# A change to a kernel

A Trainium2 kernel in Tile for eight cores. Each change is traced through the code before it is run; then its result is given, and at the end why.

## The inputs

From the reference program:

~~~python
kernel_name = 'mk_sandwich_d1_jaxref_r8_a65bbf'
~~~

The reference program's inputs, by name, type and shape, before any split over the cores:

~~~text
L0_attn_x: bfloat16 [4, 512, 256]
L0_attn_Wq: bfloat16 [256, 256]
L0_attn_Wk: bfloat16 [256, 256]
L0_attn_Wv: bfloat16 [256, 256]
L0_attn_Wo: bfloat16 [256, 256]
L0_ffn_gate_w: bfloat16 [16, 256]
L0_ffn_expert_gate_up: bfloat16 [16, 352, 256]
L0_ffn_expert_down: bfloat16 [16, 256, 176]
L0_ffn_shared_gate_up: bfloat16 [1408, 256]
L0_ffn_shared_down: bfloat16 [256, 704]
L0_ffn_shared_gate_vec: bfloat16 [1, 256]
~~~

## The kernel

This version passes the check below.

~~~python
import numpy as np
from concourse import mybir
import concourse.bass as bass
F16 = mybir.dt.float16
BF = mybir.dt.bfloat16
F32 = mybir.dt.float32
I32 = mybir.dt.int32
ACT = mybir.ActivationFunctionType
ALU = mybir.AluOpType
EPS = 1e-5
G8 = [list(range(8))]
NT = 28
def input_shard_spec():
    return {
        "L0_attn_x": (("core_a", "core_b"), None, None),
        "L0_ffn_expert_gate_up": (("core_a", "core_b", "hbm"), None, None),
        "L0_ffn_expert_down": (("core_a", "core_b", "hbm"), None, None),
    }
def _constants():
    ident = np.eye(128, dtype=np.float32)
    perm = np.zeros((128, 256), np.float32)
    for hd in range(8):
        for d in range(16):
            perm[16 * hd + d, 32 * hd + d] = 1.0
            if d % 2 == 0:
                perm[16 * hd + d + 1, 32 * hd + 16 + d] = -1.0
            else:
                perm[16 * hd + d - 1, 32 * hd + 16 + d] = 1.0
    r = np.arange(128)
    fold = ((r[:, None] // 32 == r[None, :] // 32) & (r[:, None] % 16 == r[None, :] % 16)).astype(np.float32)
    p88 = np.zeros((128, 88), np.float32)
    for e in range(2):
        for gu in range(2):
            for t in range(22):
                p88[44 * e + 22 * gu + t, 44 * (t // 11) + 22 * e + 11 * gu + t % 11] = 1.0
    c1 = np.concatenate([perm, ident], 1)
    c2 = np.concatenate([fold, p88], 1)
    inv = 10000.0 ** (-np.arange(0, 16, 2, dtype=np.float32) / 16.0)
    ang = np.arange(512, dtype=np.float32)[:, None] * inv[None, :].astype(np.float32)
    cos, sin = np.cos(ang), np.sin(ang)
    tab = np.zeros((128, 512), np.float32)
    for p in range(128):
        d = p % 32
        tab[p] = cos[:, d // 2] if d < 16 else sin[:, (d - 16) // 2]
    by_half = []
    for h in range(2):
        m = (np.arange(128)[:, None] <= 2 * np.arange(64)[None, :] + h).astype(np.float32)
        by_half.append(np.concatenate([tab[:, h::2], m], 1))
    f = np.float16
    return c1.astype(f), c2.astype(f), tab.astype(f), np.stack(by_half).astype(f)
def kernel(tc, ins, outs):
    nc = tc.nc
    ET = mybir.EngineType
    with tc.manual_schedule(engines={ET.PE, ET.Activation, ET.DVE}):
        _body(tc, nc, ins, outs)
def _body(tc, nc, ins, outs):
    c1_np, c2_np, tab_np, hq_np = _constants()
    c1_d = nc.inline_tensor(c1_np, name="c1")
    c2_d = nc.inline_tensor(c2_np, name="c2")
    tab_d = nc.inline_tensor(tab_np, name="rope")
    hq_d = nc.inline_tensor(hq_np, name="rope_half")
    x_d = ins["L0_attn_x"]
    out_d = outs[0]
    with tc.sbuf_pool(name="sb", bufs=1) as sb, tc.sbuf_pool(name="wk", bufs=3) as wk, \
            tc.psum_pool(name="ps", bufs=1) as ps:
        def big(name):
            return ps.tile([128, 2, 512], F32, name=name, tag="big", bufs=3)
        def one(name, tag="one"):
            return ps.tile([128, 512], F32, name=name, tag=tag, bufs=1)
        nc.scalar.preload_act_table_set("natural_log_exp_and_others")
        xt = [sb.tile([128, 2, 256], BF, name="xt%d" % t) for t in range(2)]
        c1 = sb.tile([128, 384], F16, name="c1")
        c2 = sb.tile([128, 216], F16, name="c2")
        tab = sb.tile([128, 512], F16, name="tab")
        wn = {nm: sb.tile([128, 2, 256], BF, name="w" + nm) for nm in ("k", "q", "v", "o")}
        def load_x(t):
            nc.sync.dma_start(out=xt[t][:], in_=x_d[0, 256 * t:256 * t + 256, :].rearrange("(j p) d -> p j d", p=128))
        def load_w(nm, eng):
            eng.dma_start(out=wn[nm][:], in_=ins["L0_attn_W" + nm].rearrange("(b p) i -> p b i", p=128))
        load_x(0)
        nc.scalar.dma_start(out=c1[:], in_=c1_d[:, :])
        load_x(1)
        load_w("q", nc.scalar)
        load_w("k", nc.scalar)
        nc.scalar.dma_start(out=tab[:], in_=tab_d[:, :])
        load_w("v", nc.scalar)
        warm = sb.tile([128, 512], BF, name="warm")
        nc.vector.memset(warm[:], 0.0)
        pid = nc.sync.partition_id()
        h = nc.sync.snap(pid % 2)
        hq = sb.tile([128, 320], F16, name="hq")
        nc.sync.dma_start(out=hq[:], in_=hq_d[bass.ds(h, 1)].rearrange("o p c -> (o p) c"))
        dve_h = nc.vector.snap(nc.vector.partition_id() % 2)
        VA = [sb.tile([128, 2, 16, 17], F16, name="VA%d" % t) for t in range(2)]
        eps = sb.tile([128, 1], F32, name="eps")
        nc.gpsimd.memset(eps[:], EPS)
        nc.gpsimd.dma_start(out=c2[:], in_=c2_d[:, :])
        for t in range(2):
            nc.gpsimd.memset(VA[t][:, :, :, 16:17], 1.0)
        gnat = sb.tile([88, 8, 256], BF, name="gnat")
        snat = sb.tile([88, 2, 256], BF, name="snat")
        dnat = sb.tile([128, 2, 2, 176], BF, name="dnat")
        sdnat = sb.tile([128, 2, 96], BF, name="sdnat")
        xq = sb.tile([128, 2, 256], BF, name="xq")
        gw = sb.tile([17, 256], BF, name="gw")
        nc.sync.dma_start(out=snat[:], in_=ins["L0_ffn_shared_gate_up"].rearrange("(g c q) h -> c q g h", g=2, c=8)[bass.ds(pid, 1)].rearrange("o q g h -> (o q) g h"))
        nc.sync.dma_start(out=sdnat[:, :, 0:88], in_=ins["L0_ffn_shared_down"].rearrange("(hh p) (c q) -> c p hh q", p=128, c=8)[bass.ds(pid, 1)].rearrange("o p hh q -> (o p) hh q"))
        nc.gpsimd.memset(sdnat[:, :, 88:96], 0.0)
        load_w("o", nc.sync)
        nc.sync.dma_start(out=gnat[:], in_=ins["L0_ffn_expert_gate_up"].rearrange("e (q j) h -> (e q) j h", j=8))
        for e in range(2):
            nc.gpsimd.dma_start(out=dnat[:, :, e, :], in_=ins["L0_ffn_expert_down"][e].rearrange("(hh p) i -> p hh i", p=128))
        nc.gpsimd.dma_start(out=gw[0:16, :], in_=ins["L0_ffn_gate_w"][:, :])
        nc.gpsimd.dma_start(out=gw[16:17, :], in_=ins["L0_ffn_shared_gate_vec"][:, :])
        nc.sync.dma_start(out=xq[:], in_=x_d[0].rearrange("(t p g) d -> g p t d", g=2, p=128)[bass.ds(h, 1)].rearrange("o p t d -> (o p) t d"))
        GS = sb.tile([128, 16, 4, 6], BF, name="GS")
        GA = [sb.tile([128, 16, 4, 11], BF, name="GA%d" % i) for i in range(2)]
        D = [sb.tile([128, 256], BF, name="D%d" % i) for i in range(4)]
        nc.gpsimd.memset(GS[:, 8:16, :, 5], 0.0)
        dre = sb.tile([128, 2, 22, 2, 8], BF, name="dre")
        perm = c1[:, 0:256]
        ident = c1[:, 256:384]
        fold = c2[:, 0:128]
        p88 = c2[0:88, 128:216]
        mask = hq[:, 256:320]
        def rsqrt_act(var, n, name):
            lv = wk.tile([128, n], F32, name="lv_" + name)
            nc.scalar.activation(out=lv[:], in_=var, func=ACT.Ln, bias=eps[:, 0:1])
            y = wk.tile([128, n], F32, name="rs_" + name)
            nc.scalar.activation(out=y[:], in_=lv[:], func=ACT.Exp, scale=-0.5)
            return y
        def rsqrt_dve(var, name):
            v = wk.tile([128, 1], F32, name="v_" + name)
            nc.vector.tensor_scalar(out=v[:], in0=var, scalar1=EPS, scalar2=256.0, op0=ALU.add, op1=ALU.mult)
            y = wk.tile([128, 1], F32, name="y_" + name)
            nc.vector.tensor_scalar(out=y[:].bitcast(I32), in0=v[:].bitcast(I32), scalar1=-0.5, scalar2=1597463007.0, op0=ALU.mult, op1=ALU.add)
            for c in (3.0, 12.0):
                a = wk.tile([128, 1], F32, name="a_" + name)
                nc.vector.scalar_tensor_tensor(out=a[:], in0=y[:], scalar=v[:, 0:1], in1=y[:], op0=ALU.mult, op1=ALU.mult)
                y2 = wk.tile([128, 1], F32, name="y2_" + name)
                nc.vector.scalar_tensor_tensor(out=y2[:], in0=a[:], scalar=c, in1=y[:], op0=ALU.subtract, op1=ALU.mult)
                y = y2
            return y
        def stats(src, mv, name):
            bs = wk.tile([128, 6], F32, name="bs_" + name)
            nc.vector.bn_stats(out=bs[:], in_=src)
            nc.vector.bn_aggr(out=mv, in_=bs[:])
        xn = [sb.tile([128, 2, 256], F16, name="xn%d" % t) for t in range(2)]
        xnT = [sb.tile([128, 2, 256], F16, name="xnT%d" % t) for t in range(2)]
        wT = {nm: sb.tile([128, 2, 512], BF, name="wT" + nm) for nm in ("k", "q")}
        wvT = sb.tile([128, 2, 256], BF, name="wvT")
        KT = [sb.tile([128, 4, 256], F16, name="KT%d" % t) for t in range(2)]
        QT = [sb.tile([128, 4, 128], F16, name="QT%d" % t) for t in range(2)]
        mv1 = [sb.tile([128, 2, 2], F32, name="mv1_%d" % t) for t in range(2)]
        rs1 = {}
        def ln1_stats(t):
            bss = []
            for j in range(2):
                bs = wk.tile([128, 6], F32, name="bs_x", tag="bs_x", bufs=4)
                nc.vector.bn_stats(out=bs[:], in_=xt[t][:, j, :])
                bss.append(bs)
            for j, bs in enumerate(bss):
                nc.vector.bn_aggr(out=mv1[t][:, j, :], in_=bs[:])
            rs1[t] = rsqrt_act(mv1[t][:, :, 1], 2, "x%d" % t)
        def ln1_apply(t):
            for j in range(2):
                nc.vector.tensor_scalar(out=xn[t][:, j, :], in0=xt[t][:, j, :], scalar1=mv1[t][:, j, 0:1], scalar2=rs1[t][:, j:j + 1],
                                        op0=ALU.subtract, op1=ALU.mult)
        def x_transpose(t):
            xp = one("xp")
            xpv = xp[:].bitcast(F16)[:, 0:512].rearrange("p (a b) -> p a b", a=2)
            for jj in range(2):
                for hh in range(2):
                    nc.tensor.transpose(xpv[:, hh, 128 * jj:128 * jj + 128], xn[t][:, jj, 128 * hh:128 * hh + 128], ident)
            nc.vector.tensor_copy(xnT[t][:], xpv)
        def w_prep(nm):
            wp = big("wp")
            for ih in range(2):
                for b in range(2):
                    nc.tensor.matmul(wp[:, ih, 256 * b:256 * b + 256], lhsT=wn[nm][:, b, 128 * ih:128 * ih + 128], rhs=perm, start=True, stop=True)
            nc.scalar.copy(wT[nm][:, 0, :], wp[:, 0, :])
            if nm == "q":
                nc.vector.tensor_copy(wT[nm][:, 1, :], wp[:, 1, :])
            else:
                nc.scalar.copy(wT[nm][:, 1, :], wp[:, 1, :])
        def wv_prep():
            wvp = one("wvp", "two")
            wvv = wvp[:].bitcast(F16)
            for b in range(2):
                for ih in range(2):
                    nc.tensor.transpose(wvv[:, 256 * ih + 128 * b:256 * ih + 128 * b + 128], wn["v"][:, b, 128 * ih:128 * ih + 128].bitcast(F16), ident)
            nc.scalar.copy(wvT[:], wvp[:].bitcast(BF)[:, 0:512].rearrange("p (a b) -> p a b", a=2))
        def q_proj(t):
            qp = big("qp")
            for g in range(4):
                for ih in range(2):
                    nc.tensor.matmul(qp[:, g // 2, 256 * (g % 2):256 * (g % 2) + 256], lhsT=wT["q"][:, ih, 128 * g:128 * g + 128],
                                     rhs=xnT[t][:, ih, :], start=(ih == 0), stop=(ih == 1))
            QA = wk.tile([128, 4, 128], F16, name="QA")
            src = qp[:].rearrange("p b (a c g) -> p g (b a) c", a=2, g=2)[:, bass.ds(dve_h, 1)].rearrange("p o a c -> p (o a) c")
            nc.vector.tensor_tensor(out=QA[:], in0=src, in1=hq[:, 128 * t:128 * t + 128].unsqueeze(1).to_broadcast([128, 4, 128]), op=ALU.mult)
            return QA
        def q_fold(t, QA):
            qs = one("qs", "two")
            nc.tensor.matmul(qs[:], lhsT=fold, rhs=QA[:].rearrange("p a b -> p (a b)"), start=True, stop=True)
            nc.scalar.mul(QT[t][:].rearrange("p a b -> p (a b)"), qs[:], 0.25)
        def k_proj(t):
            kp = big("kp")
            for g in range(4):
                for ih in range(2):
                    nc.tensor.matmul(kp[:, g // 2, 256 * (g % 2):256 * (g % 2) + 256], lhsT=wT["k"][:, ih, 128 * g:128 * g + 128],
                                     rhs=xnT[t][:, ih, :], start=(ih == 0), stop=(ih == 1))
            for g in (1, 3):
                nc.vector.tensor_tensor(out=KT[t][:, g - 1:g + 1, :], in0=kp[:, g // 2, :].rearrange("p (a c) -> p a c", a=2),
                                        in1=tab[:, 256 * t:256 * t + 256].unsqueeze(1).to_broadcast([128, 2, 256]), op=ALU.mult)
        def v_proj(t):
            vp = big("vp")[:, 0, :]
            for j in range(2):
                for ih in range(2):
                    nc.tensor.matmul(vp[:, 256 * j:256 * j + 256], lhsT=xnT[t][:, ih, 128 * j:128 * j + 128], rhs=wvT[:, ih, :], start=(ih == 0), stop=(ih == 1))
            nc.scalar.copy(VA[t][:, :, :, 0:16], vp.rearrange("p (j h d) -> p j h d", j=2, d=16))
        def prep_shared():
            sp_ = big("sp_")
            sv, sbv = sp_[:].bitcast(F16), sp_[:].bitcast(BF)
            for hh in range(2):
                for gu in range(2):
                    nc.tensor.transpose(sv[:, 0, 256 * hh + 88 * gu:256 * hh + 88 * gu + 88], snat[:, gu, 128 * hh:128 * hh + 128].bitcast(F16), ident[0:88, 0:88])
                nc.tensor.transpose(sv[0:96, 1, 128 * hh:128 * hh + 128], sdnat[:, hh, :].bitcast(F16), ident)
            yield "P"
            for hh in range(2):
                ssrc = sbv[:, 0, 256 * hh:256 * hh + 176].rearrange("p (g q) -> p g q", g=2)
                nc.vector.tensor_copy(GS[:, :, 2 * hh:2 * hh + 2, 0:5], ssrc[:, :, 0:80].rearrange("p g (m q) -> p q g m", m=5))
                nc.vector.tensor_copy(GS[:, 0:8, 2 * hh:2 * hh + 2, 5], ssrc[:, :, 80:88].rearrange("p g q -> p q g"))
                yield "D"
            nc.vector.tensor_copy(D[3][0:96, :], sbv[0:96, 1, 0:256])
            yield "D"
        def prep_gate_up():
            gps = []
            for hh in range(2):
                gp = one("gp", "two") if hh == 0 else big("gp")[:, 0, :]
                gv = (gp[:] if hh == 0 else gp).bitcast(F16)
                for j in range(8):
                    nc.tensor.transpose(gv[:, 88 * j:88 * j + 88], gnat[:, j, 128 * hh:128 * hh + 128].bitcast(F16), p88)
                gps.append((gp[:] if hh == 0 else gp).bitcast(BF))
                yield "P"
            for grp in range(2):
                for hh in range(2):
                    src = gps[hh][:, 0:704].rearrange("p (j r e c) -> p r e j c", j=8, r=2, e=2)
                    dst = GA[grp][:, :, 2 * hh:2 * hh + 2, :].rearrange("p (e j) g t -> p e j (g t)", e=2)
                    nc.vector.tensor_copy(dst, src[:, grp])
                    yield "D"
        def prep_down():
            for hh in range(2):
                nc.gpsimd.tensor_copy(dre[:, hh], dnat[:, hh].rearrange("p e (t j) -> p t e j", j=8))
            dp = one("dp", "two")
            dv, db = dp[:].bitcast(F16), dp[:].bitcast(BF)
            for gr in range(3):
                n = (128, 128, 96)[gr]
                for hh in range(2):
                    src = dre[:, hh].rearrange("p t e j -> p (t e j)")[:, 128 * gr:128 * gr + n].bitcast(F16)
                    nc.tensor.transpose(dv[0:n, 256 * gr + 128 * hh:256 * gr + 128 * hh + 128], src, ident)
            yield "P"
            for gr in range(3):
                n = (128, 128, 96)[gr]
                nc.vector.tensor_copy(D[gr][0:n, :], db[0:n, 256 * gr:256 * gr + 256])
                yield "D"
        GSall = sb.tile([128, 8 * 16, 4, 6], BF, name="GSall")
        GAall = [sb.tile([128, 8 * 16, 4, 11], BF, name="GAall%d" % i) for i in range(2)]
        DS = sb.tile([128, 6, 256], BF, name="DS")
        DA = sb.tile([128, 8, 256], BF, name="DA")
        DB = sb.tile([128, 8, 256], BF, name="DB")
        DC = sb.tile([128, 6, 256], BF, name="DC")
        def send_weights():
            gpat = "R p c -> S p R c"
            dpat = "R (t p) f -> S (R p) t f"
            def gop(dst, src):
                return (dst[:].rearrange("p (r q) a t -> p r (q a t)", r=8), src[:].rearrange("p q a t -> p (q a t)"), gpat, dst)
            sends = [gop(GSall, GS), (DS[:], D[3][0:96, :], dpat, DS), gop(GAall[0], GA[0]), (DA[:], D[0][:], dpat, DA),
                     gop(GAall[1], GA[1]), (DB[:], D[1][:], dpat, DB), (DC[:], D[2][0:96, :], dpat, DC)]
            with tc.collective(replica_groups=G8, shared_outs=[s[3][:] for s in sends], sems=7) as cc:
                incs = [cc.remote_dma_broadcast_einops(d, s, remote_sem=cc.sems[i], repeat=pat, sizes={"p": 16} if pat is dpat else None) for i, (d, s, pat, _) in enumerate(sends)]
                for i, s in enumerate(sends):
                    cc.wait_inc(cc.sems[i], incs[i], acquire=[s[3][:]])
        def w_gu(t, k, hh):
            if t >= 22:
                return GSall[:, :, 2 * hh + k, t - 22]
            return GAall[t // 11][:, :, 2 * hh + k, t % 11]
        def w_d(t):
            if t >= 22:
                return DS[:, t - 22, :]
            return (DA, DB, DC)[t // 8][:, t % 8, :]
        WoT = sb.tile([128, 2, 256], BF, name="WoT")
        gwT = sb.tile([128, 2, 17], BF, name="gwT")
        def wo_prep():
            op_ = one("op_", "two")
            ov = op_[:].bitcast(F16)
            for b in range(2):
                for hh in range(2):
                    nc.tensor.transpose(ov[:, 256 * hh + 128 * b:256 * hh + 128 * b + 128], wn["o"][:, b, 128 * hh:128 * hh + 128].bitcast(F16), ident)
            for hh in range(2):
                nc.tensor.transpose(ov[:, 512 + 32 * hh:512 + 32 * hh + 17], gw[:, 128 * hh:128 * hh + 128].bitcast(F16), ident[0:17, 0:17])
            ob_ = op_[:].bitcast(BF)
            nc.scalar.copy(WoT[:], ob_[:, 0:512].rearrange("p (a b) -> p a b", a=2))
            nc.scalar.copy(gwT[:], ob_[:, 512:576].rearrange("p (a b) -> p a b", a=2)[:, :, 0:17])
        NB = {0: (128, 64), 1: (128, 128, 128, 64)}
        W = {0: 192, 1: 448}
        def att_scores(t, g):
            res = []
            for pr in range(2):
                sx = big("sx")
                for kb in range(len(NB[t])):
                    n = NB[t][kb]
                    for i in range(2):
                        rows = slice(64 * pr + 32 * i, 64 * pr + 32 * i + 32)
                        nc.tensor.matmul(sx[:, i, 128 * kb:128 * kb + n], lhsT=KT[kb // 2][rows, g, 128 * (kb % 2):128 * (kb % 2) + 128], rhs=QT[t][rows, g, 128 - n:128],
                                         start=True, stop=True, tile_position=(64 * pr + 32 * i, 0))
                px = wk.tile([128, 2, W[t]], BF, name="px%d" % t, tag="px%d" % t, bufs=8)
                nc.scalar.activation(out=px[:], in_=sx[:, :, 0:W[t]], func=ACT.Exp)
                res.append(px)
            return res
        def att_mask(t, pxs):
            for px in pxs:
                vx = px[:, :, W[t] - 192:W[t]].rearrange("p i (a c) -> p i a c", c=64)[:, :, 0:3:2, :]
                nc.vector.tensor_tensor(out=vx, in0=vx, in1=mask.unsqueeze(1).unsqueeze(1).to_broadcast([128, 2, 2, 64]), op=ALU.mult)
        def att_pv(t, g, pxs, po):
            nb = len(NB[t])
            for j in range(4):
                hd = 4 * g + j
                px, i = pxs[j // 2], j % 2
                for kb in range(nb):
                    n = NB[t][kb]
                    nc.tensor.matmul(po[128 - n:128, hd, 0:17], lhsT=px[:, i, 128 * kb:128 * kb + n], rhs=VA[kb // 2][:, kb % 2, hd, :],
                                     start=(kb == 0), stop=(kb == nb - 1), skip_group_check=True, tile_position=(0, 128 - n))
        x1 = [sb.tile([128, 256], F32, name="x1_%d" % t) for t in range(2)]
        x1c = [sb.tile([128, 256], F32, name="x1c_%d" % t) for t in range(2)]
        xn2T = [sb.tile([128, 2, 128], F16, name="xn2T%d" % t) for t in range(2)]
        cwsg = [sb.tile([128, 2, 128], BF, name="cwsg%d" % t) for t in range(2)]
        def rsqrt_steps(var, name, out):
            v = wk.tile([128, 1], F32, name="v_" + name)
            nc.vector.tensor_scalar(out=v[:], in0=var, scalar1=EPS, scalar2=256.0, op0=ALU.add, op1=ALU.mult)
            yield "D"
            y = wk.tile([128, 1], F32, name="y_" + name)
            nc.vector.tensor_scalar(out=y[:].bitcast(I32), in0=v[:].bitcast(I32), scalar1=-0.5, scalar2=1597463007.0, op0=ALU.mult, op1=ALU.add)
            yield "D"
            for c in (3.0, 12.0):
                a = wk.tile([128, 1], F32, name="a_" + name)
                nc.vector.scalar_tensor_tensor(out=a[:], in0=y[:], scalar=v[:, 0:1], in1=y[:], op0=ALU.mult, op1=ALU.mult)
                yield "D"
                y2 = wk.tile([128, 1], F32, name="y2_" + name)
                nc.vector.scalar_tensor_tensor(out=y2[:], in0=a[:], scalar=c, in1=y[:], op0=ALU.subtract, op1=ALU.mult)
                yield "D"
                y = y2
            out.append(y)
        def ln_steps(src, name, out):
            bs = wk.tile([128, 6], F32, name="bs_" + name)
            nc.vector.bn_stats(out=bs[:], in_=src)
            yield "D"
            mv = wk.tile([128, 2], F32, name="mv_" + name)
            nc.vector.bn_aggr(out=mv[:], in_=bs[:])
            yield "D"
            out.append(mv)
            yield from rsqrt_steps(mv[:, 1:2], name, out)
        def mid(t, po, use_exp=False):
            nm = "m%d" % t
            rc = wk.tile([128, 16], F32, name="rc")
            nc.vector.reciprocal(out=rc[:], in_=po[:, :, 16])
            yield "D"
            an = wk.tile([128, 256], F16, name="an")
            nc.vector.tensor_tensor(out=an[:].rearrange("p (h d) -> p h d", d=16), in0=po[:, :, 0:16], in1=rc[:].unsqueeze(2).to_broadcast([128, 16, 16]), op=ALU.mult)
            yield "D"
            tp = one("tp", "two")
            tv = tp[:].bitcast(F16)
            for kk in range(2):
                nc.tensor.transpose(tv[:, 128 * kk:128 * kk + 128], an[:, 128 * kk:128 * kk + 128], ident)
            yield "P"
            aT = wk.tile([128, 256], F16, name="aT")
            nc.vector.tensor_copy(aT[:], tv[:, 0:256])
            yield "D"
            wo = one("wo", "two")
            for kk in range(2):
                nc.tensor.matmul(wo[:, 0:256], lhsT=aT[:, 128 * kk:128 * kk + 128], rhs=WoT[:, kk, :], start=(kk == 0), stop=(kk == 1))
            yield "P"
            o1, o2 = [], []
            yield from ln_steps(wo[:, 0:256], "a" + nm, o1)
            mv, rs = o1
            nc.vector.scalar_tensor_tensor(out=x1[t][:], in0=wo[:, 0:256], scalar=rs[:, 0:1], in1=xq[:, t, :], op0=ALU.mult, op1=ALU.add)
            yield "D"
            yield from ln_steps(x1[t][:], "b" + nm, o2)
            mv2, rs2 = o2
            xn2 = wk.tile([128, 256], F16, name="xn2")
            nc.vector.tensor_scalar(out=xn2[:], in0=x1[t][:], scalar1=mv2[:, 0:1], scalar2=rs2[:, 0:1], op0=ALU.subtract, op1=ALU.mult)
            yield "D"
            tp = one("tp2", "two")
            tv = tp[:].bitcast(F16)
            for kk in range(2):
                nc.tensor.transpose(tv[:, 128 * kk:128 * kk + 128], xn2[:, 128 * kk:128 * kk + 128], ident)
            yield "P"
            nc.vector.tensor_copy(xn2T[t][:], tv[:, 0:256].rearrange("p (a b) -> p a b", a=2))
            yield "X"
            lg = one("lg", "two")
            for kk in range(2):
                nc.tensor.matmul(lg[:, 0:17], lhsT=xn2T[t][:, kk, :], rhs=gwT[:, kk, :], start=(kk == 0), stop=(kk == 1))
            yield "P"
            l = wk.tile([128, 17], F32, name="l")
            nc.vector.tensor_copy(l[:], lg[:, 0:17])
            yield "D"
            m8 = wk.tile([128, 8], F32, name="m8")
            nc.vector.max(out=m8[:], in_=l[:, 0:16])
            ls = wk.tile([128, 17], F32, name="ls")
            nc.vector.tensor_scalar(out=ls[:, 16:17], in0=l[:, 16:17], scalar1=-1.0, scalar2=None, op0=ALU.mult)
            yield "D"
            nc.vector.tensor_scalar(out=ls[:, 0:16], in0=l[:, 0:16], scalar1=m8[:, 0:1], scalar2=None, op0=ALU.subtract)
            e = wk.tile([128, 17], F32, name="e")
            if use_exp:
                nc.scalar.activation(out=e[:], in_=ls[:], func=ACT.Exp)
            else:
                nc.scalar.activation(out=e[:], in_=ls[:], func=ACT.Tanh, scale=0.5)
            m4 = wk.tile([128, 8], F32, name="m4")
            nc.vector.tensor_copy(m4[:, 0:4], m8[:, 0:4])
            nc.vector.memset(m4[:, 4:8], 3.0e38)
            yield "D"
            rl = wk.tile([128, 16], F32, name="rl")
            nc.vector.match_replace(out=rl[:], in_to_replace=m4[:], in_values=l[:, 0:16], imm_value=-3.0e38)
            yield "D"
            sel = wk.tile([128, 16], F32, name="sel")
            nc.vector.tensor_tensor(out=sel[:], in0=rl[:], in1=l[:, 0:16], op=ALU.not_equal)
            yield "D"
            cwx = wk.tile([128, 2, 128], F16, name="cwx")
            sg = wk.tile([128, 1], F32, name="sg")
            if use_exp:
                s1 = wk.tile([128, 1], F32, name="s1")
                nc.vector.tensor_scalar(out=s1[:], in0=e[:, 16:17], scalar1=1.0, scalar2=None, op0=ALU.add)
                yield "D"
                nc.vector.reciprocal(out=sg[:], in_=s1[:])
                ex = e
            else:
                dn = wk.tile([128, 16], F32, name="dn")
                nc.vector.tensor_scalar(out=dn[:], in0=e[:, 0:16], scalar1=-1.0, scalar2=1.0, op0=ALU.mult, op1=ALU.add)
                nc.vector.tensor_scalar(out=sg[:], in0=e[:, 16:17], scalar1=-0.5, scalar2=0.5, op0=ALU.mult, op1=ALU.add)
                yield "D"
                nc.vector.reciprocal(out=dn[:], in_=dn[:])
                yield "D"
                ex = wk.tile([128, 16], F32, name="ex")
                nc.vector.scalar_tensor_tensor(out=ex[:], in0=e[:, 0:16], scalar=1.0, in1=dn[:], op0=ALU.add, op1=ALU.mult)
            yield "D"
            nc.vector.tensor_copy(cwx[:, 1, :], sg[:].to_broadcast([128, 128]))
            w = wk.tile([128, 16], F32, name="w")
            sm = wk.tile([128, 1], F32, name="sm")
            nc.vector.scalar_tensor_tensor(out=w[:], in0=sel[:], scalar=1.0, in1=ex[:, 0:16], op0=ALU.mult, op1=ALU.mult, accum_out=sm[:])
            yield "D"
            rr = wk.tile([128, 1], F32, name="rr")
            nc.vector.reciprocal(out=rr[:], in_=sm[:])
            yield "D"
            nc.vector.tensor_scalar(out=cwx[:, 0, :].rearrange("p (e j) -> p e j", j=8), in0=w[:].unsqueeze(2).to_broadcast([128, 16, 8]), scalar1=rr[:, 0:1], scalar2=None, op0=ALU.mult)
            yield "D"
            cp = one("cp", "two")
            cv = cp[:].bitcast(F16)
            for a in (1, 0):
                nc.tensor.transpose(cv[:, 128 * a:128 * a + 128], cwx[:, a, :], ident)
            yield "P"
            nc.vector.tensor_copy(cwsg[t][:], cv[:, 0:256].rearrange("p (a b) -> p a b", a=2))
            yield "D"
            mr = wk.tile([128, 1], F32, name="mr")
            nc.vector.tensor_tensor(out=mr[:], in0=mv[:, 0:1], in1=rs[:], op=ALU.mult)
            nc.vector.tensor_scalar(out=x1c[t][:], in0=x1[t][:], scalar1=mr[:, 0:1], scalar2=None, op0=ALU.subtract)
            yield "D"
        def adv(gen, n):
            for _ in range(n):
                if next(gen, None) is None:
                    return
        def until(gen, label):
            for got in gen:
                if got == label:
                    return
        quads = [(22, 23, 24, 25), (26, 27, 0, 1)] + [tuple(range(2 + 4 * i, 6 + 4 * i)) for i in range(5)]
        def moe_up(t, qi):
            gu = big("gu")
            for k in range(2):
                for ti, tile in enumerate(quads[qi]):
                    for hh in range(2):
                        nc.tensor.matmul(gu[:, k, 128 * ti:128 * ti + 128], lhsT=w_gu(tile, k, hh), rhs=xn2T[t][:, hh, :], start=(hh == 0), stop=(hh == 1))
            return gu
        def moe_scale(t, qi, ht, h2):
            for (a, b, which) in (((0, 4, 1),), ((0, 2, 1), (2, 4, 0)))[qi] if qi < 2 else ((0, 4, 0),):
                eng = nc.vector if t == 0 and qi < 3 else nc.gpsimd
                eng.tensor_tensor(out=h2[:, a:b, :], in0=ht[:, a:b, :], in1=cwsg[t][:, which, :].unsqueeze(1).to_broadcast([128, b - a, 128]), op=ALU.mult)
        def moe_down(t, qi, h2, y):
            for ti, tile in enumerate(quads[qi]):
                nc.tensor.matmul(y[:, 0:256], lhsT=h2[:, ti, :], rhs=w_d(tile), start=(qi == 0 and ti == 0), stop=(qi == 6 and ti == 3))
        every = [sb.tile([128, 8, 256], BF, name="every%d" % t) for t in range(2)]
        def final(t, y):
            if t == 0:
                o = []
                yield from ln_steps(y[:, 0:256], "f0", o)
                mv, rs = o
            else:
                mv = wk.tile([128, 2], F32, name="mvf")
                stats(y[:, 0:256], mv[:], "f")
                rs = rsqrt_act(mv[:, 1:2], 1, "f")
            t0 = wk.tile([128, 256], F32, name="t0")
            nc.vector.tensor_scalar(out=t0[:], in0=y[:, 0:256], scalar1=mv[:, 0:1], scalar2=rs[:, 0:1], op0=ALU.subtract, op1=ALU.mult)
            yield "D"
            ob = wk.tile([128, 256], BF, name="ob", tag="ob", bufs=2)
            nc.vector.tensor_tensor(out=ob[:], in0=t0[:], in1=x1c[t][:], op=ALU.add)
            with tc.collective(replica_groups=G8, shared_outs=[every[t][:]], sems=1) as cc:
                inc = cc.remote_dma_broadcast_einops(every[t][:], ob[:], remote_sem=cc.sems[0], repeat="R p f -> S p R f")
                cc.wait_inc(cc.sems[0], inc, acquire=[every[t][:]])
            nc.sync.dma_start(out=out_d[:, :, :].rearrange("b (t p h) d -> t p b (h d)", t=2, h=2)[t],
                              in_=every[t][:].rearrange("p (b h) d -> p b (h d)", h=2))
            yield "D"
        wps = big("wps")
        for i in range(8):
            nc.tensor.matmul(wps[:, 0, :], lhsT=warm[:, 0:128], rhs=warm[:], start=True, stop=True)
        ln1_stats(0)
        ln1_stats(1)
        ln1_apply(0)
        w_prep("q")
        x_transpose(0)
        ln1_apply(1)
        w_prep("k")
        x_transpose(1)
        wv_prep()
        pS = prep_shared()
        adv(pS, 1)
        QA = q_proj(0)
        adv(pS, 3)
        k_proj(0)
        q_fold(0, QA)
        poA = one("poA")
        poA_ = poA[:].rearrange("p (h d) -> p h d", d=32)
        pA = [att_scores(0, 0)]
        v_proj(0)
        att_mask(0, pA[0])
        pA.append(att_scores(0, 1))
        QA = q_proj(1)
        att_pv(0, 0, pA[0], poA_)
        att_mask(0, pA[1])
        pA.append(att_scores(0, 2))
        k_proj(1)
        att_pv(0, 1, pA[1], poA_)
        att_mask(0, pA[2])
        q_fold(1, QA)
        pA.append(att_scores(0, 3))
        att_pv(0, 2, pA[2], poA_)
        v_proj(1)
        pB = [att_scores(1, 0)]
        att_mask(0, pA[3])
        wo_prep()
        att_pv(0, 3, pA[3], poA_)
        pG = prep_gate_up()
        adv(pG, 2)
        mA = mid(0, poA_)
        adv(mA, 2)
        adv(pG, 2)
        pB.append(att_scores(1, 1))
        adv(mA, 1)
        att_mask(1, pB[0])
        adv(pG, 2)
        adv(mA, 1)
        poB = one("poB")
        poB_ = poB[:].rearrange("p (h d) -> p h d", d=32)
        adv(mA, 1)
        att_pv(1, 0, pB[0], poB_)
        pB.append(att_scores(1, 2))
        adv(mA, 6)
        att_mask(1, pB[1])
        adv(mA, 3)
        att_pv(1, 1, pB[1], poB_)
        pB.append(att_scores(1, 3))
        pD = prep_down()
        adv(mA, 4)
        adv(pD, 1)
        adv(mA, 2)
        att_mask(1, pB[2])
        adv(pD, 3)
        send_weights()
        until(mA, "X")
        att_pv(1, 2, pB[2], poB_)
        gus = {0: moe_up(0, 0)}
        att_mask(1, pB[3])
        att_pv(1, 3, pB[3], poB_)
        adv(mA, 2)
        mB = mid(1, poB_)
        adv(mB, 2)
        gus[1] = moe_up(0, 1)
        adv(mA, 100)
        ys, h2s, hts = {}, {}, {}
        plan = {1: (1, 0, 1), 2: (1, 0, 3), 3: (0, 2, 3), 4: (0, 2, 3), 5: (0, 2, 3), 6: (1, 1, 0), 7: (1, 1, 2), 8: (0, 4, 4), 9: (1, 2, 0)}
        fplan = {10: (0, 1, 2), 11: (0, 2, 3), 12: (0, 2, 9)}
        gen = mB
        LAG = 3
        for k in range(14 + LAG):
            t, qi = k // 7, k % 7
            if k == 10:
                adv(mB, 100)
                gen = final(0, ys[0])
            p = plan.get(k, fplan.get(k, (0, 0, 0)))
            if k < 14:
                if k not in gus:
                    gus[k] = moe_up(t, qi)
                adv(gen, p[0])
                hs = wk.tile([128, 512], BF, name="hs", tag="hs", bufs=4)
                nc.scalar.activation(out=hs[:], in_=gus[k][:, 0, :], func=ACT.Silu)
                adv(gen, p[1])
                ht = wk.tile([128, 4, 128], BF, name="ht", tag="ht", bufs=5)
                nc.vector.tensor_tensor(out=ht[:].rearrange("p a b -> p (a b)"), in0=gus[k][:, 1, :], in1=hs[:], op=ALU.mult)
                adv(gen, p[2])
                hts[k] = ht
            for kk in {7: (), 8: (), 9: (7, 8, 9)}.get(k, (k,) if k < 14 else ()):
                h2s[kk] = wk.tile([128, 4, 128], BF, name="h2", tag="h2", bufs=6)
                moe_scale(kk // 7, kk % 7, hts[kk], h2s[kk])
            if k >= LAG:
                kk = k - LAG
                if kk % 7 == 0:
                    ys[kk // 7] = one("y%d" % (kk // 7), "one" if kk == 0 else "two")
                moe_down(kk // 7, kk % 7, h2s[kk], ys[kk // 7])
            if k == 13:
                nc.scalar.preload_act_table_set("natural_log_exp_and_others")
        adv(final(1, ys[1]), 100)
~~~

## The check

Each version is built for the chip and then run in the instruction-level simulator with its race detector on. The run must end, and the outputs must be finite and agree with the reference within bounds. A version can fail by a data race, a semaphore race, a deadlock, NaN or inf, wrong values, a read of memory that it has not written, or a refusal by the build. The simulator fills memory that was never written with NaN and refuses most reads of bytes that still belong to an earlier tile. Tile gives a tile its slot at its first write; tiles of one tag take their slots in the order in which the code first writes them, while other ready work may be reordered; a deadlock over slots is found when the kernel is built.

## Change 1, to the kernel above

~~~diff
--- before.py
+++ after.py
@@ -147,9 +147,9 @@
             nc.vector.bn_aggr(out=mv, in_=bs[:])
         xn = [sb.tile([128, 2, 256], F16, name="xn%d" % t) for t in range(2)]
         xnT = [sb.tile([128, 2, 256], F16, name="xnT%d" % t) for t in range(2)]
-        wT = {nm: sb.tile([128, 2, 512], BF, name="wT" + nm) for nm in ("k", "q")}
+        wT = {nm: [sb.tile([128, 512], BF, name="wT%s%d" % (nm, i)) for i in range(2)] for nm in ("k", "q")}
         wvT = sb.tile([128, 2, 256], BF, name="wvT")
-        KT = [sb.tile([128, 4, 256], F16, name="KT%d" % t) for t in range(2)]
+        KT = [[sb.tile([128, 2, 256], F16, name="KT%d%d" % (t, g)) for g in range(2)] for t in range(2)]
         QT = [sb.tile([128, 4, 128], F16, name="QT%d" % t) for t in range(2)]
         mv1 = [sb.tile([128, 2, 2], F32, name="mv1_%d" % t) for t in range(2)]
         rs1 = {}
@@ -178,11 +178,11 @@
             for ih in range(2):
                 for b in range(2):
                     nc.tensor.matmul(wp[:, ih, 256 * b:256 * b + 256], lhsT=wn[nm][:, b, 128 * ih:128 * ih + 128], rhs=perm, start=True, stop=True)
-            nc.scalar.copy(wT[nm][:, 0, :], wp[:, 0, :])
+            nc.scalar.copy(wT[nm][0][:], wp[:, 0, :])
             if nm == "q":
-                nc.vector.tensor_copy(wT[nm][:, 1, :], wp[:, 1, :])
+                nc.vector.tensor_copy(wT[nm][1][:], wp[:, 1, :])
             else:
-                nc.scalar.copy(wT[nm][:, 1, :], wp[:, 1, :])
+                nc.scalar.copy(wT[nm][1][:], wp[:, 1, :])
         def wv_prep():
             wvp = one("wvp", "two")
             wvv = wvp[:].bitcast(F16)
@@ -190,29 +190,35 @@
                 for ih in range(2):
                     nc.tensor.transpose(wvv[:, 256 * ih + 128 * b:256 * ih + 128 * b + 128], wn["v"][:, b, 128 * ih:128 * ih + 128].bitcast(F16), ident)
             nc.scalar.copy(wvT[:], wvp[:].bitcast(BF)[:, 0:512].rearrange("p (a b) -> p a b", a=2))
-        def q_proj(t):
-            qp = big("qp")
+        def proj(nm, t, out):
+            p = big(nm + "p")
             for g in range(4):
                 for ih in range(2):
-                    nc.tensor.matmul(qp[:, g // 2, 256 * (g % 2):256 * (g % 2) + 256], lhsT=wT["q"][:, ih, 128 * g:128 * g + 128],
+                    nc.tensor.matmul(p[:, g // 2, 256 * (g % 2):256 * (g % 2) + 256], lhsT=wT[nm][ih][:, 128 * g:128 * g + 128],
                                      rhs=xnT[t][:, ih, :], start=(ih == 0), stop=(ih == 1))
+                if g == 1:
+                    yield "P"
+            out.append(p)
+            yield "P"
+        def q_proj(t, out):
+            ps_ = []
+            yield from proj("q", t, ps_)
             QA = wk.tile([128, 4, 128], F16, name="QA")
-            src = qp[:].rearrange("p b (a c g) -> p g (b a) c", a=2, g=2)[:, bass.ds(dve_h, 1)].rearrange("p o a c -> p (o a) c")
+            src = ps_[0][:].rearrange("p b (a c g) -> p g (b a) c", a=2, g=2)[:, bass.ds(dve_h, 1)].rearrange("p o a c -> p (o a) c")
             nc.vector.tensor_tensor(out=QA[:], in0=src, in1=hq[:, 128 * t:128 * t + 128].unsqueeze(1).to_broadcast([128, 4, 128]), op=ALU.mult)
-            return QA
+            out.append(QA)
+            yield "D"
         def q_fold(t, QA):
             qs = one("qs", "two")
             nc.tensor.matmul(qs[:], lhsT=fold, rhs=QA[:].rearrange("p a b -> p (a b)"), start=True, stop=True)
             nc.scalar.mul(QT[t][:].rearrange("p a b -> p (a b)"), qs[:], 0.25)
         def k_proj(t):
-            kp = big("kp")
-            for g in range(4):
-                for ih in range(2):
-                    nc.tensor.matmul(kp[:, g // 2, 256 * (g % 2):256 * (g % 2) + 256], lhsT=wT["k"][:, ih, 128 * g:128 * g + 128],
-                                     rhs=xnT[t][:, ih, :], start=(ih == 0), stop=(ih == 1))
-            for g in (1, 3):
-                nc.vector.tensor_tensor(out=KT[t][:, g - 1:g + 1, :], in0=kp[:, g // 2, :].rearrange("p (a c) -> p a c", a=2),
+            ps_ = []
+            yield from proj("k", t, ps_)
+            for g in range(2):
+                nc.vector.tensor_tensor(out=KT[t][g][:], in0=ps_[0][:, g, :].rearrange("p (a c) -> p a c", a=2),
                                         in1=tab[:, 256 * t:256 * t + 256].unsqueeze(1).to_broadcast([128, 2, 256]), op=ALU.mult)
+                yield "D"
         def v_proj(t):
             vp = big("vp")[:, 0, :]
             for j in range(2):
@@ -235,25 +241,23 @@
             nc.vector.tensor_copy(D[3][0:96, :], sbv[0:96, 1, 0:256])
             yield "D"
         def prep_gate_up():
-            gps = []
+            gp = big("gp")
+            gv, gb = gp[:].bitcast(F16), gp[:].bitcast(BF)
             for hh in range(2):
-                gp = one("gp", "two") if hh == 0 else big("gp")[:, 0, :]
-                gv = (gp[:] if hh == 0 else gp).bitcast(F16)
                 for j in range(8):
-                    nc.tensor.transpose(gv[:, 88 * j:88 * j + 88], gnat[:, j, 128 * hh:128 * hh + 128].bitcast(F16), p88)
-                gps.append((gp[:] if hh == 0 else gp).bitcast(BF))
+                    nc.tensor.transpose(gv[:, hh, 88 * j:88 * j + 88], gnat[:, j, 128 * hh:128 * hh + 128].bitcast(F16), p88)
                 yield "P"
             for grp in range(2):
                 for hh in range(2):
-                    src = gps[hh][:, 0:704].rearrange("p (j r e c) -> p r e j c", j=8, r=2, e=2)
+                    src = gb[:, hh, 0:704].rearrange("p (j r e c) -> p r e j c", j=8, r=2, e=2)
                     dst = GA[grp][:, :, 2 * hh:2 * hh + 2, :].rearrange("p (e j) g t -> p e j (g t)", e=2)
                     nc.vector.tensor_copy(dst, src[:, grp])
                     yield "D"
         def prep_down():
             for hh in range(2):
                 nc.gpsimd.tensor_copy(dre[:, hh], dnat[:, hh].rearrange("p e (t j) -> p t e j", j=8))
-            dp = one("dp", "two")
-            dv, db = dp[:].bitcast(F16), dp[:].bitcast(BF)
+            dp = big("dp")[:, 0, :]
+            dv, db = dp.bitcast(F16), dp.bitcast(BF)
             for gr in range(3):
                 n = (128, 128, 96)[gr]
                 for hh in range(2):
@@ -304,20 +308,17 @@
             nc.scalar.copy(gwT[:], ob_[:, 512:576].rearrange("p (a b) -> p a b", a=2)[:, :, 0:17])
         NB = {0: (128, 64), 1: (128, 128, 128, 64)}
         W = {0: 192, 1: 448}
-        def att_scores(t, g):
-            res = []
-            for pr in range(2):
-                sx = big("sx")
-                for kb in range(len(NB[t])):
-                    n = NB[t][kb]
-                    for i in range(2):
-                        rows = slice(64 * pr + 32 * i, 64 * pr + 32 * i + 32)
-                        nc.tensor.matmul(sx[:, i, 128 * kb:128 * kb + n], lhsT=KT[kb // 2][rows, g, 128 * (kb % 2):128 * (kb % 2) + 128], rhs=QT[t][rows, g, 128 - n:128],
-                                         start=True, stop=True, tile_position=(64 * pr + 32 * i, 0))
-                px = wk.tile([128, 2, W[t]], BF, name="px%d" % t, tag="px%d" % t, bufs=8)
-                nc.scalar.activation(out=px[:], in_=sx[:, :, 0:W[t]], func=ACT.Exp)
-                res.append(px)
-            return res
+        def att_pair(t, g, pr):
+            sx = big("sx")
+            for kb in range(len(NB[t])):
+                n = NB[t][kb]
+                for i in range(2):
+                    rows = slice(64 * pr + 32 * i, 64 * pr + 32 * i + 32)
+                    nc.tensor.matmul(sx[:, i, 128 * kb:128 * kb + n], lhsT=KT[kb // 2][g // 2][rows, g % 2, 128 * (kb % 2):128 * (kb % 2) + 128], rhs=QT[t][rows, g, 128 - n:128],
+                                     start=True, stop=True, tile_position=(64 * pr + 32 * i, 0))
+            px = wk.tile([128, 2, W[t]], BF, name="px%d" % t, tag="px%d" % t, bufs=8)
+            nc.scalar.activation(out=px[:], in_=sx[:, :, 0:W[t]], func=ACT.Exp)
+            return px
         def att_mask(t, pxs):
             for px in pxs:
                 vx = px[:, :, W[t] - 192:W[t]].rearrange("p i (a c) -> p i a c", c=64)[:, :, 0:3:2, :]
@@ -516,85 +517,118 @@
         ln1_apply(0)
         w_prep("q")
         x_transpose(0)
+        w_prep("k")
         ln1_apply(1)
-        w_prep("k")
+        Q = [[], []]
+        gq = q_proj(0, Q[0])
+        adv(gq, 3)
+        wv_prep()
         x_transpose(1)
-        wv_prep()
+        gk = k_proj(0)
+        adv(gk, 2)
+        q_fold(0, Q[0][0])
+        adv(gk, 2)
+        v_proj(0)
         pS = prep_shared()
-        adv(pS, 1)
-        QA = q_proj(0)
-        adv(pS, 3)
-        k_proj(0)
-        q_fold(0, QA)
+        wo_prep()
+        P = {}
+        def S(t, i):
+            P[t, i] = att_pair(t, i // 2, i % 2)
+        def M(t, i):
+            att_mask(t, [P[t, i]])
         poA = one("poA")
         poA_ = poA[:].rearrange("p (h d) -> p h d", d=32)
-        pA = [att_scores(0, 0)]
-        v_proj(0)
-        att_mask(0, pA[0])
-        pA.append(att_scores(0, 1))
-        QA = q_proj(1)
-        att_pv(0, 0, pA[0], poA_)
-        att_mask(0, pA[1])
-        pA.append(att_scores(0, 2))
-        k_proj(1)
-        att_pv(0, 1, pA[1], poA_)
-        att_mask(0, pA[2])
-        q_fold(1, QA)
-        pA.append(att_scores(0, 3))
-        att_pv(0, 2, pA[2], poA_)
+        def PV(t, g, po):
+            att_pv(t, g, [P[t, 2 * g], P[t, 2 * g + 1]], po)
+        S(0, 0); S(0, 1)
+        adv(pS, 4)
+        S(0, 2); M(0, 0); M(0, 1)
+        gq = q_proj(1, Q[1])
+        adv(gq, 1)
+        S(0, 3)
+        PV(0, 0, poA_)
+        adv(gq, 2)
+        M(0, 2); M(0, 3)
+        S(0, 4)
+        gk = k_proj(1)
+        adv(gk, 1)
+        S(0, 5)
+        PV(0, 1, poA_)
+        M(0, 4); M(0, 5)
+        S(0, 6)
+        adv(gk, 2)
+        q_fold(1, Q[1][0])
+        S(0, 7)
+        PV(0, 2, poA_)
+        M(0, 6); M(0, 7)
+        adv(gk, 1)
+        S(1, 0)
+        PV(0, 3, poA_)
+        mA = mid(0, poA_)
+        adv(mA, 2)
+        S(1, 1)
+        adv(mA, 1)
         v_proj(1)
-        pB = [att_scores(1, 0)]
-        att_mask(0, pA[3])
-        wo_prep()
-        att_pv(0, 3, pA[3], poA_)
+        adv(mA, 2)
         pG = prep_gate_up()
-        adv(pG, 2)
-        mA = mid(0, poA_)
-        adv(mA, 2)
-        adv(pG, 2)
-        pB.append(att_scores(1, 1))
+        adv(pG, 1)
+        S(1, 2)
+        M(1, 0)
         adv(mA, 1)
-        att_mask(1, pB[0])
+        M(1, 1)
+        adv(mA, 2)
+        adv(pG, 1)
+        adv(mA, 2)
+        S(1, 3)
+        poB = one("poB")
+        poB_ = poB[:].rearrange("p (h d) -> p h d", d=32)
+        PV(1, 0, poB_)
+        adv(mA, 2)
+        M(1, 2)
         adv(pG, 2)
         adv(mA, 1)
-        poB = one("poB")
-        poB_ = poB[:].rearrange("p (h d) -> p h d", d=32)
-        adv(mA, 1)
-        att_pv(1, 0, pB[0], poB_)
-        pB.append(att_scores(1, 2))
-        adv(mA, 6)
-        att_mask(1, pB[1])
-        adv(mA, 3)
-        att_pv(1, 1, pB[1], poB_)
-        pB.append(att_scores(1, 3))
+        S(1, 4)
+        M(1, 3)
+        adv(mA, 2)
+        adv(pG, 2)
+        adv(mA, 2)
+        PV(1, 1, poB_)
+        S(1, 5)
+        M(1, 4)
+        adv(mA, 2)
         pD = prep_down()
-        adv(mA, 4)
         adv(pD, 1)
         adv(mA, 2)
-        att_mask(1, pB[2])
-        adv(pD, 3)
+        S(1, 6)
+        adv(pD, 1)
+        M(1, 5)
+        adv(mA, 2)
+        PV(1, 2, poB_)
+        S(1, 7)
+        nc.scalar.preload_act_table_set("silu_and_others")
+        adv(pD, 2)
         send_weights()
         until(mA, "X")
-        att_pv(1, 2, pB[2], poB_)
+        M(1, 6); M(1, 7)
         gus = {0: moe_up(0, 0)}
-        att_mask(1, pB[3])
-        att_pv(1, 3, pB[3], poB_)
-        adv(mA, 2)
+        PV(1, 3, poB_)
         mB = mid(1, poB_)
-        adv(mB, 2)
-        gus[1] = moe_up(0, 1)
-        adv(mA, 100)
         ys, h2s, hts = {}, {}, {}
-        plan = {1: (1, 0, 1), 2: (1, 0, 3), 3: (0, 2, 3), 4: (0, 2, 3), 5: (0, 2, 3), 6: (1, 1, 0), 7: (1, 1, 2), 8: (0, 4, 4), 9: (1, 2, 0)}
-        fplan = {10: (0, 1, 2), 11: (0, 2, 3), 12: (0, 2, 9)}
-        gen = mB
+        plan = {0: (0, 1, 1, 2), 1: (0, 0, 4, 4), 2: (0, 1, 2, 0), 3: (1, 1, 0, 2), 4: (1, 1, 4, 4), 5: (1, 0, 4, 4), 6: (1, 1, 1, 1),
+                7: (1, 1, 1, 2), 8: (1, 0, 4, 4), 9: (1, 1, 2, 0), 10: (2, 0, 2, 2), 11: (2, 0, 2, 3), 12: (2, 0, 2, 9)}
+        late = {0: (), 1: (), 2: (0, 1, 2), 7: (), 8: (), 9: (7, 8, 9)}
+        gens = {0: mA, 1: mB}
         LAG = 3
         for k in range(14 + LAG):
             t, qi = k // 7, k % 7
+            if k == 3:
+                adv(mA, 100)
+                adv(mB, 2)
             if k == 10:
                 adv(mB, 100)
-                gen = final(0, ys[0])
-            p = plan.get(k, fplan.get(k, (0, 0, 0)))
+                gens[2] = final(0, ys[0])
+            p = plan.get(k, (0, 0, 0, 0))
+            gen, p = gens[p[0]], p[1:]
             if k < 14:
                 if k not in gus:
                     gus[k] = moe_up(t, qi)
@@ -606,7 +640,7 @@
                 nc.vector.tensor_tensor(out=ht[:].rearrange("p a b -> p (a b)"), in0=gus[k][:, 1, :], in1=hs[:], op=ALU.mult)
                 adv(gen, p[2])
                 hts[k] = ht
-            for kk in {7: (), 8: (), 9: (7, 8, 9)}.get(k, (k,) if k < 14 else ()):
+            for kk in late.get(k, (k,) if k < 14 else ()):
                 h2s[kk] = wk.tile([128, 4, 128], BF, name="h2", tag="h2", bufs=6)
                 moe_scale(kk // 7, kk % 7, hts[kk], h2s[kk])
             if k >= LAG:
~~~

### Trace

1. The diff, in order.
- `wT` becomes two [128, 512] tiles per name. `KT[t]` becomes two [128, 2, 256] tiles, indexed by `g // 2` and `g % 2`.
- `w_prep` writes `wT[nm][0]` and `wT[nm][1]`.
- `proj`, `q_proj` and `k_proj` become generators, still on tag "big".
- `prep_gate_up` uses one two-bank "big" tile instead of one "two" and one "big". `prep_down` moves `dp` from "two" to "big".
- `att_scores` becomes `att_pair`, one "big" tile per call.
- The driver is reordered and `preload_act_table_set("silu_and_others")` is added.
- `plan` gains a generator index, `late` defers `moe_scale` for k = 0 and 1, and `gus[1]` is no longer built early.

2. Split tiles. `wT[nm][ih][:, 128 * g:...]` has 512 columns, and g = 3 ends at 512. `KT[kb // 2][g // 2][rows, g % 2, ...]` is written by `out=KT[t][g][:]` from `ps_[0][:, g, :]`. Bank g of `p` holds heads-groups 2g and 2g+1, so group 3 lands in `KT[t][1]` row 1, which is what `g=3` reads. Bytes are unchanged: 2 × 1024 each. The indices agree.

3. Are generators advanced far enough before their products are read?
- `q_proj` yields P, P, D. `adv(gq, 3)` finishes it, so `Q[0][0]` exists at `q_fold(0, ...)`.
- For t = 1 the calls are 1 + 2 = 3, before `q_fold(1, Q[1][0])`.
- `k_proj` yields P, P, D, D. For t = 0 the calls are 2 + 2. For t = 1 they are 1 + 2 + 1, the last just before `S(1, 0)`. Both `KT[1]` tiles are written before their first reader.
- `pS` yields 4 and receives 4. `pG` yields P, P and four D, and receives 1 + 1 + 2 + 2. `pD` yields 4 and receives 1 + 1 + 2.

All of GS, GA and D are written before `send_weights()`.

4. Masks against PV. `PV(0, 0)` follows M(0,0) and M(0,1); `PV(0, 3)` follows M(0,6) and M(0,7). `PV(1, 1)` follows M(1,2) and M(1,3). `PV(1, 2)` follows M(1,4) and M(1,5), and `PV(1, 3)` follows M(1,6) and M(1,7). `VA[1]` comes from `v_proj(1)`, before `PV(1, 0)`. Tag px0 and tag px1 each take 8 tiles in 8 slots, so none is reused.

5. Counts for `mA`. Reaching "X" takes 25 steps: rc, an, tp, aT, wo (5), 8 for the first LN, x1, 8 for the second, xn2, tp2, X. Calls before `until` give 23, so `until` takes steps 24 and 25, and `moe_up(0, 0)` then reads a written `xn2T[0]`. After X there are 15 steps: lg, l, m8, ls/e/m4, rl, sel, dn, reciprocal, ex, w, rr, cwx, cp, cwsg, x1c. The plan gives 1+1+2, 0+4+4 and 1+2+0, or 15, by the end of k = 2. `cwsg[0]` is step 14, and `moe_scale` for 0, 1 and 2 runs after those calls in k = 2.

6. Counts for `mB`. At k = 3 come 2 steps, then 3, giving 5. k = 4 brings 14, k = 5 brings 22 and k = 6 brings 25, which is X. `moe_up(1, 0)` at k = 7 thus reads a written `xn2T[1]`. k = 7 gives 29, k = 8 gives 37 and k = 9 gives 40, the end, so `cwsg[1]` at step 39 precedes the deferred scales of 7, 8 and 9. `final(0)` starts at k = 10, after `moe_down` of kk = 6 at k = 9.

7. Tags "one" and "two", one slot each.
- "one": xp, xp, poA, poB, y0. poA's readers rc and an are emitted by `adv(mA, 2)` before poB's first write. poB's readers come in `adv(mB, 2)` at k = 3, ahead of `moe_down` kk = 0.
- "two": wvp, qs, op_, qs, then the five of `mA`, the five of `mB`, then y1 at k = 10. `mA` is finished by k = 3, before `mB` writes its tp. `mB` is finished before y1.

Each reader is emitted ahead of the next writer.

8. Tag "big", three slots. Does a first write ever need a release that sits later on its own chain? Early on each tile's readers precede the fourth tile. The tight place is `S(0, 7)`. `kp` for t = 1 is followed by S(0,5), S(0,6) and S(0,7), and at S(0,7) only the first DVE read of `kp` has been emitted. The second read, `KT[1][1]`, comes after `M(0, 7)`, which needs exp of S(0,7). Under a strict rotation this would be a cycle.

9. That suspicion depends on the slot rule. The allocator takes a slot from a free pool at the first write. S(0,5) and S(0,6) have their only reader, the Exp in `att_pair`, emitted just after their matmuls. One of their slots frees with no dependence on `kp`. So S(0,7) can take S(0,5)'s slot while `kp` stays live, and no cycle forms.

10. The same shape at `gp`: S(1,2), S(1,3) and S(1,4) are written while two `gp` copies remain. Live are `gp` plus at most two score tiles, whose Exps are emitted. S(1,4) can use the slot of S(1,2). `dp` is followed by S(1,6) and S(1,7), and all its copies are emitted before `moe_up(0, 0)`. In the loop each `gus[k]` is read in its own trip.

11. PSUM shapes. `gv[:, hh, 88 * j:...]` ends at 704 of 1024 half-words, inside one bank. `dp` ends at 768. Both halves are transposed, then read as BF through the same tile, so dependencies are tracked. A transpose clears written-bits over its bank, as the Trainium skill's PSUM page says, but nothing accumulates in these tiles. In `proj`, each start/stop pair over `ih` finishes before the next group opens in that bank, and the pairs interleaved between its halves write other banks.

12. Other wk tags. ht has 5 slots: at k = 5 tile 0 is reused, read at k = 2; at k = 12 tile 7 is reused, read at k = 9. h2 has 6: tile 6 reuses tile 0, consumed at k = 3, and tile 9 reuses tile 3, consumed at k = 6. hs is read in its own trip.

13. The added preload sits on ACT after the Exp of S(1,7), the last Exp before the closing preload. Later functions are copies, Tanh and Silu. The Trainium skill says the back end places a load before any activation needing one, so Tanh is covered either way. Whether that set name is in the table is not shown; the skill's printed list is only partial.

14. Weighing: operands keep their engines, and no write falls after its first read. The riskiest new access is the slot of `S(0, 7)` while `kp` is half read; it closes on `nc.scalar.activation(out=px[:], in_=sx[:, :, 0:W[t]], func=ACT.Exp)`, which frees an earlier score tile. The remaining doubt is a slot deadlock if slots rotate strictly. The forecast is a pass.

Verdict before the run: it passes the check (chance of passing: 74 in 100).

### Result

The version passed the check.

## Why change 1 passed

A near version read memory that it had not written, or went out of bounds:

~~~text
concourse.bass_interp.WorkerFailure: Worker process crashed during simulation: 1 (exit code 1), 2 (exit code 1), 3 (exit code 1), 4 (exit code 1), 5 (exit code 1), 6 (exit code 1), 7 (exit code 1), 8 (exit code 1)
Worker 1 raised RuntimeError: Attempt to read data for sbuf tensor xn2T1_193 (id: 65) accessed memory that's uninitialized
(The other workers' errors are in this exception's `raised`, and on stderr.)
~~~

From that version to this one:

~~~diff
--- before.py
+++ after.py
@@ -615,5 +615,5 @@
         mB = mid(1, poB_)
         ys, h2s, hts = {}, {}, {}
-        plan = {0: (0, 1, 1, 2), 1: (0, 0, 4, 4), 2: (0, 1, 2, 0), 3: (1, 1, 0, 2), 4: (1, 1, 4, 4), 5: (1, 0, 4, 4), 6: (1, 1, 1, 0),
+        plan = {0: (0, 1, 1, 2), 1: (0, 0, 4, 4), 2: (0, 1, 2, 0), 3: (1, 1, 0, 2), 4: (1, 1, 4, 4), 5: (1, 0, 4, 4), 6: (1, 1, 1, 1),
                 7: (1, 1, 1, 2), 8: (1, 0, 4, 4), 9: (1, 1, 2, 0), 10: (2, 0, 2, 2), 11: (2, 0, 2, 3), 12: (2, 0, 2, 9)}
         late = {0: (), 1: (), 2: (0, 1, 2), 7: (), 8: (), 9: (7, 8, 9)}
~~~

The deciding place is `xn2T[1]`, which has no slack. `moe_up(1, 0)` is emitted at the top of trip k = 7, before that trip's first `adv`, so `mid(1, ...)` must already have reached `yield "X"`, its step 25. Steps 1 to 5 end at `wo`, 8 LN steps give 13, `x1` is 14, 8 more give 22, then `xn2` 23, `tp2` 24, and the copy into `xn2T[t]` is 25.

Calls on `mB`: `adv(mB, 2)` plus 3 at k = 3 make 5, 9 more make 14, 8 make 22, and `6: (1, 1, 1, 1)` brings exactly 25.

The near version has `6: (1, 1, 1, 0)` and stops at 24, so the matmul reads a tile with no earlier write in program order. Its message names `xn2T1_193` and "uninitialized", which matches.

The deciding rule comes from the code: a generator emits its instructions only when advanced, so a read emitted earlier has no writer to depend on. The kernel before the change also reached 25: 2 + 2 + 4 + 5 + 5 + 5 + 2.

The other margins hold: `cwsg[1]` is step 39 of 40 reached at k = 9, before the deferred scales. `mA` makes 23 calls, then `until` runs 24 and 25.

On a chip. No chip run of this version is shown, and a pass in the simulator leaves that open.

The trace in hindsight. Step 6 decided it: it counted `mB` to 25 at k = 6, the same number the near version misses by one. Step 10 is false in "S(1,2), S(1,3) and S(1,4) are written while two `gp` copies remain": four copies remain at S(1,2) and S(1,3), two only at S(1,4); its conclusion stands. Step 9 rested on the free-pool slot rule; the pass settles that no slot cycle arises at `S(0, 7)`. Step 13 is false in naming copies among the later functions: after that preload and up to the closing one the code emits only Tanh and Silu on `nc.scalar`, and the last `nc.scalar.copy` is in `v_proj(1)`; its conclusion stands. Its doubt about the name `silu_and_others` is settled for the build and simulator. Step 14 ranked the `S(0, 7)` slot riskiest, while the zero-slack count of step 6 is where the near version broke.

To carry over. When a change re-times generators that emit instructions, count the `next` calls up to each yield whose write a later emitted read needs, and look for counts with no slack.
